# A change to a kernel

A Trainium2 kernel in raw Bass. Each change is traced through the code before it is run; then its result is given, and at the end why.

## The inputs

From the reference program:

~~~python
kernel_name = 'mk_prb_d1_jaxref_r8_17d34e'
~~~

The reference program's inputs, by name, type and shape:

~~~text
L0_attn_hidden_states: float32 [1, 1024, 256]
L0_attn_Wq: float32 [256, 256]
L0_attn_Wk: float32 [256, 256]
L0_attn_Wv: float32 [256, 256]
L0_attn_Wo: float32 [256, 256]
L0_attn_splat_positions: float32 [16, 8, 16]
L0_attn_splat_directions: float32 [16, 8, 16]
L0_attn_splat_log_scales: float32 [16, 8]
L0_attn_splat_log_amplitudes: float32 [16, 8]
L0_attn_directional_strength: float32 []
L0_attn_position_sensitivity: float32 []
L0_attn_gsa_strength: float32 []
L0_ffn_input_ids: int32 [4, 128]
L0_ffn_gate_w: float32 [16, 256]
L0_ffn_gate_b: float32 [16]
L0_ffn_W1: float32 [16, 176, 256]
L0_ffn_W3: float32 [16, 176, 256]
L0_ffn_W2: float32 [16, 256, 176]
L0_ffn_Ws1: float32 [176, 256]
L0_ffn_Ws3: float32 [176, 256]
L0_ffn_Ws2: float32 [256, 176]
~~~

## The kernel

This version passes the check below. Parts that the changes do not touch are left out, as marked.

~~~python
from contextlib import ExitStack
import concourse.bass as bass
from concourse import mybir
def bass_splat_attention_moe_layer(nc, x, wqkvo, positions, directions, log_scales, log_amplitudes,
                                   strength, sensitivity, gsa_gate, gate_w, gate_b,
                                   w13, w2, ws13, ws2, out):
    f32, bf16, u32 = mybir.dt.float32, mybir.dt.bfloat16, mybir.dt.uint32
    ALU, ACT, AX = mybir.AluOpType, mybir.ActivationFunctionType, mybir.AxisListType
    T, D = x.shape
    P = 128
    NT = T // P
    KD = D // P
    H, NS, HD = 16, 8, 16
    E, I, CAP = 16, 176, 128
    I2 = I // 2
    CH = 512
    NC = T // CH
    TC = CH // P
    GH = 2
    NG = H // GH
    NH = NG // 2
    EG = E // NH
    SG = NT // NH
    SPL = 3
    RUNS = [(0, 0, 3, 0), (3, 0, 2, 1), (5, 0, 1, 2)]
    KR = HD * 6
    KS = KR + 2
    NEG = -1.0e30
    DUMP = E * CAP
    EPS = 1e-5
    xn_d = nc.dram_tensor("xn_scratch", (T, D), f32).ap()
    ids_d = nc.dram_tensor("ids_scratch", (DUMP + 2 * T, 1), u32).ap()
    ye_d = nc.dram_tensor("ye_scratch", (E * CAP, D), f32).ap()
    parts_d = [nc.dram_tensor(f"parts_scratch{n}", (H, SPL, HD, T), bf16).ap() for n in range(4)]
    ctx = ExitStack()
    with ctx:
        def sb(name, shape, dt):
            return ctx.enter_context(nc.sbuf_tensor(name, shape, dt))
        def sem(name):
            return ctx.enter_context(nc.semaphore(name))
        acc = sb("acc", [P, NT, D], f32)
        xn = sb("xn", [P, NT, D], f32)
        xnT = sb("xnT", [P, KD, T], f32)
# ... lines 44 to 46 left out
        stage = [sb(f"stage{n}", [KS, 2, GH, T], bf16) for n in range(4)]
        qs, ks, fq, fk = stage
        arena_p = sb("arena_p", [P, 4, 1024], f32)
        arena_o = sb("arena_o", [P, 4, T], f32)
        rest_ = sb("rest", [P, 2, T], f32)
        split = sb("split", [P, 4, SPL, 2, T], bf16)
        sq = split[:, 2:4, :, :, :].rearrange("p a b c t -> p (a b c t)").bitcast(f32)[:, 0:2 * KD * T] \
            .rearrange("p (s m t) -> p s m t", s=2, m=KD)
        qkT = arena_p[:, :, :].rearrange("p (s m) t -> p s m t", s=2)
        feat = arena_o[:, :, :].rearrange("p (s m) t -> p s m t", s=2)
        probs = arena_p[:, :, :].rearrange("p (v s) (h n) -> p v s h n", v=2, h=GH)
        GW = GH * HD
        o_nat = arena_o[:, :, :].rearrange("p a t -> p (a t)")[:, 0:NT * (D + GW)].rearrange("p (n d) -> p n d", d=D + GW)
        oT = rest_
        gath = split[:, :, :, :, :].rearrange("p a b c t -> p (a b c t)").bitcast(f32)[:, 0:2 * NT * D] \
            .rearrange("p (k n d) -> p k n d", k=2, n=NT)
        w13_sb = sb("w13_sb", [P, EG, KD, 2 * I], f32)
# ... lines 64 to 94 left out
        par = sb("par", [P, 24], f32)
# ... lines 96 to 99 left out
        gT = sb("gT", [P, 3, P], f32)
# ... lines 101 to 114 left out
        ps = ctx.enter_context(nc.psum_tensor("ps", [P, 8, CH], f32))
        psb = ps[:, :, :].rearrange("p b n -> p (b n)").bitcast(bf16).rearrange("p (b n) -> p b n", b=8)
        par_in, wqk_in, wvo_in, gate_in, ws_in = (sem(n) for n in ("par_in", "wqk_in", "wvo_in", "gate_in", "ws_in"))
# ... lines 118 to 122 left out
        xn_ready, par_exp, gw_ready, gate_dve, gate_act = (sem(n) for n in ("xn_ready", "par_exp", "gw_ready", "gate_dve", "gate_act"))
        ohs_ready, slots_ready, v_done = sem("ohs_ready"), sem("slots_ready"), sem("v_done")
        first_part, squares, features, parts_ready = sem("first_part"), sem("squares"), sem("features"), sem("parts_ready")
        pro_full = sem("pro_full")
        xn_out, ids0_out, ids_out, ids_in = sem("xn_out"), sem("ids0_out"), sem("ids_out"), sem("ids_in")
        parts_out = [sem(f"parts_out{n}") for n in range(8)]
# ... lines 129 to 138 left out
        th_ready = sem("th_ready")
        ye_out = [sem(f"ye_out{n}") for n in range(EG)]
        gath_in = [sem(f"gath_in{n}") for n in range(NT)]
        y_out = sem("y_out")
        ident_ready, block_ready = sem("ident_ready"), sem("block_ready")
        second_rest, second_part = sem("second_rest"), sem("second_part")
        block = ctx.enter_context(nc.Block())
        PRO = [("xnT", (k, tq)) for tq in range(NC) for k in range(KD)] + [("gate", 0)]
        PRO += [("proj", (s, 0, tc)) for s in range(2) for tc in range(NC)] + [("par", 0)]
        PRO += [("proj", (s, 1, tc)) for s in range(2) for tc in range(NC)]
        PRO += [("cum", 0)]
        PRO += [("feat", (s, tc, w)) for s in range(2) for tc in range(NC) for w in range(2)]
        PRO += [("v", n) for n in range(NT // 2)]
        READER = {"xnT": "act", "par": "dve", "gate": "dve", "proj": "act", "feat": "act", "cum": "dve", "v": "act"}
        PB = 5
        pro_act, pro_dve = sem("pro_act"), sem("pro_dve")
        reads = []
        for n, (kind, _) in enumerate(PRO):
            who = READER[kind]
            reads.append((pro_act if who == "act" else pro_dve, 1 + sum(READER[k] == who for k, _ in PRO[:n])))
        PAIRS = [(ic, 2 * p) for ic in range(NC) for p in range((ic + 1) * TC // 2)]
        NP = len(PAIRS)
        NSLOT = 4 * NP
        max0 = [("max2", (h,)) for h in range(GH)] + [("max", (h, it, 0)) for h in range(GH) for it in range(2, TC)]
        max1 = [("max", (h, it, pc)) for h in range(GH) for it in range(TC, NT) for pc in range(2)]
        def spread(tasks, first, last):
            return [(first + (last + 1 - first) * n // len(tasks), t) for n, t in enumerate(tasks)]
        def slotted(*lists):
            slots = [[] for _ in range(NSLOT)]
            for entries in lists:
                for at, t in entries:
                    slots[at].append(t)
            return slots
        EXPERT, SHARED = ("xT", "gu", "hT", "y"), ("gu", "hT", "y")
# ... lines 173 to 183 left out
        END = [("oT", 1), ("rows", (1, 1)), ("out", (TC, 1)), ("out", (TC + 2, 1))]
        PRE = max0 + [("shift", 0)] + max1 + [("shift", 1)]
        AB = 3
        def banked(plan):
            return [t for slot in plan for t in slot if t[0] != "add"]
        NPRE, N1 = len(PRE), len(banked(PLAN1))
        assert NPRE % AB == 0 and N1 % AB == 0
        before2, at = {}, NPRE + NH * N1
# ... lines 192 to 195 left out
        def place(g, task, phase):
            if phase == 0:
                n = PRE.index(task)
                return 5 + n % AB, n + 1
            if phase == 1:
                n = banked(PLAN1).index(task)
                return 5 + n % AB, g * N1 + (NPRE + n + 1)
            n = before2[g] + (END if g == NG else banked(PLAN2[g])).index(task)
            return 5 + n % AB, n + 1
        def shape_of(ic, jb):
            off = max(0, jb * P - ic * CH)
            return off, jb // TC == ic
        SPLIT_ORDER = [(0, 0), (1, 0), (2, 1), (2, 0), (3, 1), (3, 0), (0, 1), (1, 1)]
        def shape_of(ic, jb):
            off = max(0, jb * P - ic * CH)
            return off, jb // TC == ic
        @block.gpsimd
        def _(pool):
            steps = [0]
            def link(ins):
                steps[0] += 1
                ins.then_inc(pool_step, 1)
                pool.wait_ge(pool_step, steps[0])
            def select(t, op, fill, base, pattern, mult):
                return nc.gpsimd.affine_select(out=t, in_=t, compare_op=op, fill=fill, base=base,
                                               pattern=pattern, channel_multiplier=mult)
# ... lines 222 to 226 left out
            for half in range(2):
# ... lines 228 to 230 left out
                ins.then_inc(block_ready, 1)
                pool.wait_ge(block_ready, half + 1)
            pool.dma_start(ids_d[0:DUMP, :].rearrange("(e c) o -> e (c o)", c=CAP), zero_i[:, :]).then_inc(ids0_out, 16)
            nc.gpsimd.iota(iota_i[:, :, :], [[T, 2], [P, NT]], base=DUMP, channel_multiplier=1)
# ... lines 235 to 264 left out
            def values(g):
                src = v_all[:, :, bass.ds(g * (GH * HD), GH * HD)].rearrange("p n (h d) -> p n h d", h=GH)
                dst = v_st[:, bass.ds(g % 2, 1), :, :, 0:HD].rearrange("p o n h d -> p (o n) h d")
                nc.gpsimd.tensor_copy(dst, src).then_inc(v_ready, 1)
            def gather(g, f, first):
                if not first:
                    pool.wait_ge(aux_full, place(g - 1, ("xT", f), 1)[1])
                    pool.wait_ge(xe_in[f], 16 * g)
                nc.gpsimd.tensor_copy(ids_cur[:, f, :], ids_sb[:, bass.ds(g * EG + f, 1)]).then_inc(pool_ids, 1)
                pool.wait_ge(pool_ids, g * EG + (f + 1))
                pool.nop(nofuse=True)
                nc.gpsimd.indirect_dma_start(
                    out=xe[:, f, :], out_offset=None, in_=xn_d[:, :],
                    in_offset=bass.IndirectOffsetOnAxis(ap=ids_cur[:, f, :], axis=0)).then_inc(xe_in[f], 16)
# ... lines 279 to 283 left out
            with pool.Fori(1, NH) as g:
                for f in range(EG):
                    gather(g, f, False)
                pool.wait_ge(acc_full, g * NC)
                values(g + 1)
            for f in range(EG):
                pool.wait_ge(ye_out[f], 16 * NH)
            for g in range(NH, NG - 1):
                for n in range({NH: NT}.get(g, 0)):
# ... lines 293 to 296 left out
                    if n == 1:
                        pool.wait_ge(acc_full, g * NC)
                        values(g + 1)
                if g > NH:
                    pool.wait_ge(acc_full, g * NC)
                    values(g + 1)
        @block.sync
        def _(sp):
# ... lines 305 to 308 left out
            for w in range(2):
                sp.dma_start(wt[:, w, :, :], w_v[:, w, :, :]).then_inc(wqk_in, 16)
            for w in range(2, 4):
                sp.dma_start(wt[:, w, :, :], w_v[:, w, :, :]).then_inc(wvo_in, 16)
            sp.wait_ge(xn_ready, NT)
            sp.dma_start(xn_d.rearrange("(n p) d -> p n d", p=P), xn[:, :, :]).then_inc(xn_out, 16)
            def parts_to_dram(at):
                n, m = SPLIT_ORDER[at]
                sp.wait_ge(parts_ready, at + 1)
                for s in range(SPL):
                    slot = s if n % 2 == 0 else SPL - 1 - s
                    if n < 2:
                        dst = parts_d[n][m * NS:(m + 1) * NS, slot, :, :]
                    else:
                        dst = parts_d[n][:, slot, m * NS:(m + 1) * NS, :]
                    sp.dma_start(dst, split[:, n, s, m, :]).then_inc(parts_out[at], 16)
            def load_rows(g, pr, n, done):
                for row, qp, num, kp in RUNS:
                    part = qp if n % 2 == 0 else kp
                    src = parts_d[n][bass.ds(g * GH, GH), part:part + num, :, :].rearrange("h s r t -> (s r) h t")
                    sp.dma_start(stage[n][row * HD:(row + num) * HD, pr, :, :], src).then_inc(done[pr], 16)
            def load_qk(g, pr):
                load_rows(g, pr, 0, qk_in)
                load_rows(g, pr, 1, qk_in)
            def load_f(g, pr):
                load_rows(g, pr, 2, f_in)
                load_rows(g, pr, 3, f_in)
            def shift_rows(g, ic, pr, phase):
                sp.wait_ge(aux_free, place(g, ("shift", ic), phase)[1])
                for hl in range(2):
                    for h in range(GH):
                        row = (hl * GH + h) * TC
                        sp.dma_start(qs[KR + hl:KR + hl + 1, pr, h, ic * CH:(ic + 1) * CH],
                                     mT[row:row + TC, ic, :]).then_inc(shift_in[ic], 16)
            parts_to_dram(0)
            parts_to_dram(1)
            for at in range(2):
                sp.wait_ge(parts_out[at], 16 * SPL)
            sp.wait_ge(consts, 1)
            load_qk(0, 0)
            for f in range(EG):
                sp.dma_start(w13_sb[:, f, :, :], w13[f, :, :].rearrange("(k p) i -> p k i", p=P)).then_inc(w_in[f], 16)
                sp.dma_start(w2_sb[:, f, :, :], w2[f, :, :].rearrange("(k p) d -> p k d", p=I2)).then_inc(w_in[f], 16)
            for at in range(2, 6):
                parts_to_dram(at)
            for at in range(2, 6):
                sp.wait_ge(parts_out[at], 16 * SPL)
            load_f(0, 0)
            for ic in range(NC):
                shift_rows(-1, ic, 0, 0)
            for at in range(6, 8):
                parts_to_dram(at)
            for at in range(6, 8):
                sp.wait_ge(parts_out[at], 16 * SPL)
            def expert_out(g, f):
                sp.wait_ge(aux_free, place(g, ("y", f), 1)[1])
                sp.dma_start(ye_d[bass.ds((g * EG + f) * CAP, CAP), :], ye[:, f, :]).then_inc(ye_out[f], 16)
            def expert_in(g, f):
                sp.dma_start(w13_sb[:, f, :, :], w13[bass.ds(g * EG + f, 1), :, :]
                             .rearrange("o (k p) i -> p (o k) i", p=P)).then_inc(w_in[f], 16)
                sp.dma_start(w2_sb[:, f, :, :], w2[bass.ds(g * EG + f, 1), :, :]
                             .rearrange("o (k p) d -> p (o k) d", p=I2)).then_inc(w_in[f], 16)
            def body(g, pr, phase):
                if phase == 1 or g < NG - 1:
                    sp.wait_ge(acc_full, g * NC)
                    load_qk(g + 1, 1 - pr)
                    load_f(g + 1, 1 - pr)
                if phase == 1:
                    for f in range(EG):
                        expert_out(g, f)
                        if isinstance(g, int) and g == NH - 1:
                            if f == 0:
                                sp.dma_start(w13_sb[:, 0, :, :], ws13.rearrange("(k p) i -> p k i", p=P)).then_inc(ws_in, 16)
                                sp.dma_start(w2_sb[:, 0, :, :], ws2.rearrange("(k p) d -> p k d", p=I2)).then_inc(ws_in, 16)
                        else:
                            expert_in(g + 1, f)
                if phase == 1 or g < NG - 1:
                    for ic in range(NC):
                        shift_rows(g, ic, 1 - pr, phase)
            with sp.Fori(0, NH // 2 - 1) as it:
                body(it * 2, 0, 1)
                body(it * 2 + 1, 1, 1)
            body(NH - 2, 0, 1)
            body(NH - 1, 1, 1)
            for g in range(NH, NG):
                body(g, g % 2, 2)
            for g, n in ((NG - 1, 0), (NG - 1, 2), (NG, TC), (NG, TC + 2)):
                sp.wait_ge(aux_free, place(g, ("out", (n, 2 if n < TC else 1)), 2)[1])
                sp.dma_start(out[n * P:(n + 2) * P, :].rearrange("(n p) d -> p n d", p=P), acc[:, n:n + 2, :]).then_inc(y_out, 16)
            sp.wait_ge(y_out, 16 * 4)
        @block.scalar
        def _(act):
            A = nc.scalar.activation
            for dst, src in ((pos[:, :], positions), (dire[:, :], directions), (LS, log_scales), (LA, log_amplitudes)):
                act.dma_start(dst, src).then_inc(par_in, 16)
            for dst, src in ((PS, sensitivity), (DS, strength), (GG, gsa_gate)):
                act.dma_start(dst, src.to_broadcast((P, 1))).then_inc(par_in, 16)
            act.dma_start(gw_sb[:, :, :], gate_w.rearrange("(k p) e -> p k e", p=P)).then_inc(gate_in, 16)
            act.dma_start(gb_sb[:, 0, :], gate_b.to_broadcast((P, E))).then_inc(gate_in, 16)
            act.wait_ge(norm_ready, 1)
            A(NRM, NSQ, ACT.Sqrt).then_inc(norm_root, 1)
            act.wait_ge(var_ready, 1)
            A(vstd[:, 1, :], vstd[:, 0, :], ACT.Sqrt).then_inc(var_root, 1)
            def bank_ready(n):
                act.wait_ge(pro_full, n + 1)
                return ps[:, n % PB, :]
            def evacuate(n):
                kind, a = PRO[n]
                b = bank_ready(n)
                if kind == "xnT":
                    k, tq = a
                    A(xnT[:, k, tq * CH:(tq + 1) * CH], b, ACT.Copy).then_inc(pro_act, 1)
                elif kind == "proj":
                    s, m, tc = a
                    A(qkT[:, s, m, tc * CH:(tc + 1) * CH], b, ACT.Copy).then_inc(pro_act, 1)
                elif kind == "feat":
                    s, tc, w = a
                    A(feat[:, s, w, tc * CH:(tc + 1) * CH], b, ACT.Exp if w == 0 else ACT.Tanh,
                      bias=BG if w == 0 else BD).then_inc(pro_act, 1)
                else:
                    A(v_all[:, 2 * a:2 * a + 2, :].rearrange("p n d -> p (n d)"), b, ACT.Copy).then_inc(v_done, 1)
            def part0(at):
                n, m = SPLIT_ORDER[at]
                src = qkT[:, n, m, :] if n < 2 else feat[:, n - 2, m, :]
                if n < 2:
                    act.wait_ge(pro_act, reads[PRO.index(("proj", (n, m, 1)))][1])
                else:
                    act.wait_ge(features, n - 1)
                A(split[:, n, 0, m, :], src, ACT.Copy, scale=0.25 if n == 0 else 1.0).then_inc(first_part, 1)
            def part1(at):
                n, m = SPLIT_ORDER[at]
                act.wait_ge(second_rest, at + 1)
                A(split[:, n, 1, m, :], rest_[:, at % 2, :], ACT.Copy).then_inc(second_part, 1)
            tasks = [n for n, (k, _) in enumerate(PRO) if READER[k] == "act"]
            for n in tasks[:4]:
                evacuate(n)
            act.wait_ge(par_in, 16 * 7)
            A(IS2, LS, ACT.Exp, scale=-2.0)
            A(AMP, LA, ACT.Exp)
            A(EG_, GG, ACT.Exp, scale=-1.0).then_inc(par_exp, 1)
            act.wait_ge(gate_dve, 1)
            A(g_[2][:, :, :], g_[1][:, :, :], ACT.Exp, scale=-1.0).then_inc(gate_act, 1)
            evacuate(tasks[4])
            act.wait_ge(gate_dve, 2)
            A(g_[4][:, :, :], g_[3][:, :, :], ACT.Ln).then_inc(gate_act, 1)
            evacuate(tasks[5])
            act.wait_ge(gate_dve, 3)
            A(g_[10][:, :, :], g_[11][:, :, :], ACT.Sqrt).then_inc(gate_act, 1)
            evacuate(tasks[6])
            evacuate(tasks[7])
            part0(0)
            part0(1)
            for n in tasks[8:12]:
                evacuate(n)
            part1(0)
            part1(1)
            act.wait_ge(gw_ready, 1)
            for n in tasks[12:20]:
                evacuate(n)
            for at in range(2, 8, 2):
                part0(at)
                part0(at + 1)
                if at == 2:
                    for n in tasks[20:]:
                        evacuate(n)
                part1(at)
                part1(at + 1)
            act.wait_ge(parts_ready, 8)
            def body(g, plan, phase):
                for p, (ic, jb) in enumerate(PAIRS):
                    for turn in range(4):
                        var, s = divmod(turn, 2)
                        ready, done = (std_ready, std_exp) if var == 0 else (gsa_ready, gsa_exp)
                        off, _ = shape_of(ic, jb + s)
                        act.wait_ge(ready, g * (2 * NP) + (2 * p + s + 1))
                        A(probs[:, var, s, :, off:CH], ps[:, 1 + 2 * s:3 + 2 * s, off:CH], ACT.Exp).then_inc(done, 1)
                        for t in plan[4 * p + turn]:
                            if t[0] == "gu":
                                bank, count = place(g, t, phase)
                                act.wait_ge(aux_full, count)
                                A(th[:, :], ps[:, bank, 0:I], ACT.Tanh, scale=0.5).then_inc(th_ready, 1)
            with act.Fori(0, NH) as g:
                body(g, PLAN1, 1)
# ... lines 492 to 494 left out
        def _(pe):
            M = nc.tensor.matmul
            pe.wait_ge(ident_ready, 1)
            def take(n):
                if n >= PB:
                    s, c = reads[n - PB]
                    if PRO[n - PB][0] == "v":
                        s = v_done
                    pe.wait_ge(s, c)
                return ps[:, n % PB, :]
            for n, (kind, a) in enumerate(PRO):
# ... lines 506 to 512 left out
                elif kind == "par":
                    pe.wait_ge(gw_ready, 1)
                    for w in range(3):
                        last = nc.tensor.transpose(b[:, w * P:(w + 1) * P], gwide[:, w, :], ident[:, :])
                elif kind == "gate":
                    pe.wait_ge(gate_in, 32)
                    pe.wait_ge(pro_act, KD * NC)
                    for t in range(NT):
                        for k in range(KD):
                            last = M(b[:, t * E:(t + 1) * E], xnT[:, k, t * P:(t + 1) * P], gw_sb[:, k, :],
                                     start=k == 0, stop=k == KD - 1)
                elif kind == "proj":
                    s, m, tc = a
                    pe.wait_ge(wqk_in, 32)
                    for k in range(KD):
                        last = M(b, wt[:, s, k, m * P:(m + 1) * P], xnT[:, k, tc * CH:(tc + 1) * CH],
                                 start=k == 0, stop=k == KD - 1)
                elif kind == "feat":
                    s, tc, w = a
                    pe.wait_ge(pro_dve, 2)
                    pe.wait_ge(squares, 4)
                    for m in range(KD):
                        half = slice(64 * m, 64 * m + 64)
                        cols = slice(tc * CH, (tc + 1) * CH)
                        if w == 0:
                            M(b[half, :], gT[:, 0, half], sq[:, s, m, cols], start=True, stop=False)
                            last = M(b[half, :], gT[:, 1, half], qkT[:, s, m, cols], start=False, stop=True)
                        else:
                            last = M(b[half, :], gT[:, 2, half], qkT[:, s, m, cols], start=True, stop=True)
                elif kind == "cum":
                    pe.wait_ge(ohs_ready, 1)
                    pe.wait_ge(consts, 1)
# ... lines 545 to 549 left out
                else:
                    pe.wait_ge(wvo_in, 32)
                    for i in range(2):
                        for k in range(KD):
                            last = M(b[:, i * D:(i + 1) * D], xnT[:, k, (2 * a + i) * P:(2 * a + i + 1) * P],
                                     wt[:, 2, k, :], start=k == 0, stop=k == KD - 1)
                last.then_inc(pro_full, 1)
            def aux(g, t, phase, pr):
                kind, a = t
# ... lines 559 to 578 left out
                elif kind == "shift":
                    pe.wait_ge(mhl_ready, (g + 1) * NC + (a + 1))
                    ins = nc.tensor.transpose(psb[0:2 * GH * TC, bank, 0:P],
                                              mhl[:, a, :, :].rearrange("p s c -> p (s c)"), ident_b[:, :])
# ... lines 583 to 604 left out
                elif kind == "oT":
                    pe.wait_ge(acc_free, g * NC + (2 if a == 1 else 3))
                    for i in range(TC):
                        ins = nc.tensor.transpose(b[:, i * P:(i + 1) * P], pv_sb[:, i * P:(i + 1) * P], ident[:, :])
                elif kind == "rows":
                    k, tq = a
                    pe.wait_ge(o_ready, NH * NC + 1 if k == 0 else NG * NC + tq)
                    for i in range(TC):
                        ins = nc.tensor.transpose(b[:, i * P:(i + 1) * P], o_nat[:, tq * TC + i, GW + k * P:GW + (k + 1) * P], ident[:, :])
# ... lines 614 to 645 left out
            def splat(g, pr, p, s):
                ic, jb = PAIRS[p]
                off, _ = shape_of(ic, jb + s)
                pe.wait_ge(std_exp, g * (2 * NP) + (2 * p + s + 1))
                for h in range(GH):
                    ins = M(ps[:, 1 + 2 * s + h, off:CH], fk[:, pr, h, (jb + s) * P:(jb + s + 1) * P],
                            fq[:, pr, h, ic * CH + off:(ic + 1) * CH], start=False, stop=True,
                            skip_group_check=True)
                ins.then_inc(gsa_ready, 1)
            def pv(g, pr, p, s):
                ic, jb = PAIRS[p]
                off, _ = shape_of(ic, jb + s)
                if jb + s == 0:
                    pe.wait_ge(acc_free, g * NC + (ic + 1))
                    pe.wait_ge(v_ready, g + 1)
                pe.wait_ge(gsa_exp, g * (2 * NP) + (2 * p + s + 1))
# ... lines 662 to 667 left out
                if end:
                    ins.then_inc(acc_full, 1)
            def body(g, pr, plan, phase, half):
                nxt = half + pr
                last = phase == 2 and g == NG - 1
                def slot(n):
                    for t in plan[n]:
                        if t[0] in ("max", "max2"):
                            pe.wait_ge(qk_in[1 - pr], (nxt + 1) * 96)
                        aux(g, t, phase, 1 - pr)
                pe.wait_ge(f_in[pr], (half + 1) * 96)
                for p in range(NP):
                    slot(4 * p)
                    splat(g, pr, p, 0)
                    slot(4 * p + 1)
                    splat(g, pr, p, 1)
                    slot(4 * p + 2)
                    for s in range(2):
                        pv(g, pr, p, s)
                        if p + 1 < NP:
                            std(g, pr, p + 1, s)
                        elif not last:
                            if s == 0:
                                pe.wait_ge(qk_in[1 - pr], (nxt + 1) * 96)
                            std(g + 1, 1 - pr, 0, s)
                        if s == 0:
                            slot(4 * p + 3)
            pe.wait_ge(pro_act, reads[len(PRO) - NT // 2 - 1][1])
            pe.wait_ge(v_done, NT // 2)
            std(0, 0, 0, 0)
# ... lines 698 to 706 left out
        def _(dve):
            V = nc.vector
            steps, base = [0], [0]
            def link(ins):
                steps[0] += 1
                ins.then_inc(dve_step, 1)
                dve.wait_ge(dve_step, base[0] + steps[0])
            def tt(out, a, b, op):
                return V.tensor_tensor(out, a, b, op)
            dve.wait_ge(par_in, 16 * 7)
            tt(tmp16[:, 0, :], dire[:, :], dire[:, :], ALU.mult)
            link(tt(tmp16[:, 1, :], pos[:, :], pos[:, :], ALU.mult))
            V.reduce_sum(PP, tmp16[:, 1, :], AX.X)
            V.reduce_sum(NSQ, tmp16[:, 0, :], AX.X).then_inc(norm_ready, 1)
            for t in range(NT):
                dve.wait_ge(x_in[t // TC], 16)
# ... lines 723 to 730 left out
            for t in range(NT):
                V.tensor_scalar(xn[:, t, :], acc[:, t, :], mv[:, t, 0:1], vstd[:, 0, t:t + 1],
                                ALU.subtract, ALU.mult).then_inc(xn_ready, 1)
            dve.wait_ge(norm_root, 1)
            dve.wait_ge(par_exp, 1)
# ... lines 736 to 753 left out
            link(V.reduce_sum(PD, tmp16[:, 0, :], AX.X))
            V.tensor_scalar(blendw[:, 3:4], blendw[:, 2:3], 1.0, None, ALU.mult)
            V.tensor_scalar(blendw[:, 0:1], blendw[:, 2:3], -1.0, 1.0, ALU.mult, ALU.add)
            V.tensor_scalar(blendw[:, 1:2], blendw[:, 2:3], -1.0, 1.0, ALU.mult, ALU.add)
            V.tensor_scalar(BD, PD, -1.0, None, ALU.mult).then_inc(gw_ready, 1)
            n = PRO.index(("gate", 0))
            dve.wait_ge(pro_full, n + 1)
            flat = ps[:, n % PB, 0:NT * E].rearrange("p (n e) -> p n e", e=E)
            G = [g[:, :, :] for g in g_]
            R = [r_[:, n, :] for n in range(16)]
            def row(r):
                return r.unsqueeze(2).to_broadcast((P, NT, E))
            V.tensor_copy(G[0], flat).then_inc(pro_dve, 1)
            dve.wait_ge(pro_dve, 1)
            V.scalar_tensor_tensor(out=G[1], in0=G[0], scalar=-1.0, in1=G[0], op0=ALU.mult, op1=ALU.max).then_inc(gate_dve, 1)
            V.tensor_scalar(G[5], G[0], 0.0, None, ALU.max)
            dve.wait_ge(gate_act, 1)
            V.tensor_scalar(G[3], G[2], 1.0, None, ALU.add).then_inc(gate_dve, 1)
            dve.wait_ge(gate_dve, 2)
# ... lines 773 to 776 left out
            link(tt(G[9], G[7], G[2], ALU.mult))
            link(tt(G[8], G[8], G[2], ALU.mult))
            dve.wait_ge(gate_act, 2)
            link(tt(G[8], G[8], G[4], ALU.mult))
            link(tt(G[8], G[8], G[9], ALU.add))
            tt(G[11], G[8], G[5], ALU.add).then_inc(gate_dve, 1)
            dve.wait_ge(gate_act, 3)
            link(tt(G[11], G[10], gb_sb[:, :, :].to_broadcast((P, NT, E)), ALU.add))
            choose, score, oh = G[11], G[10], [G[2], G[5]]
            dve.wait_ge(consts, 1)
            for k in range(2):
                link(V.reduce_max(R[0], choose, AX.X))
                link(tt(G[1], choose, row(R[0]), ALU.is_ge))
                link(tt(G[1], G[1], iota_r[:, :, :], ALU.mult))
                link(V.reduce_max(R[1], G[1], AX.X))
                link(tt(oh[k], G[1], row(R[1]), ALU.is_equal))
                if k == 0:
                    link(V.scalar_tensor_tensor(out=choose, in0=oh[0], scalar=NEG, in1=choose, op0=ALU.mult, op1=ALU.add))
                link(tt(G[1], oh[k], score, ALU.mult))
                link(V.reduce_sum(R[2 + k], G[1], AX.X))
            tt(ohs[:, :, :], oh[0], oh[1], ALU.add).then_inc(ohs_ready, 1)
            link(tt(R[4], R[2], R[3], ALU.add))
            link(V.reciprocal(R[5], R[4]))
            def slots():
                n = PRO.index(("cum", 0))
                dve.wait_ge(pro_full, n + 1)
                V.tensor_copy(G[7], ps[:, n % PB, 0:NT * E].rearrange("p (n e) -> p n e", e=E)).then_inc(pro_dve, 1)
                dve.wait_ge(pro_dve, 3)
                link(tt(G[8], G[7], iota_s[:, :, :], ALU.add))
                for k in range(2):
                    tt(G[9], oh[k], G[7], ALU.mult)
                    link(tt(G[1], oh[k], G[8], ALU.mult))
                    V.reduce_sum(R[6], G[9], AX.X)
                    link(V.reduce_sum(R[7], G[1], AX.X))
                    link(V.tensor_scalar(R[8], R[6], float(CAP), None, ALU.is_lt))
                    tt(R[9], R[2 + k], R[5], ALU.mult)
                    tt(R[10], R[7], R[8], ALU.mult)
                    link(tt(R[11], R[7], dump[:, k, :], ALU.subtract))
                    tt(pairw[:, k, :], R[9], R[8], ALU.mult)
                    V.tensor_copy(gidx[:, k, :], R[10])
                    link(tt(R[12], R[11], R[8], ALU.mult))
                    link(tt(R[13], R[12], dump[:, k, :], ALU.add))
                    V.tensor_copy(sidx[:, k, :], R[13]).then_inc(slots_ready, 1)
            def part_pair(at0):
                for at in (at0, at0 + 1):
                    n, m = SPLIT_ORDER[at]
                    src = qkT[:, n, m, :] if n < 2 else feat[:, n - 2, m, :]
                    dve.wait_ge(first_part, at + 1)
                    if at >= 2:
                        dve.wait_ge(parts_ready, at - 1)
                    V.scalar_tensor_tensor(out=rest_[:, at % 2, :], in0=src, scalar=0.25 if n == 0 else 1.0,
                                           in1=split[:, n, 0, m, :], op0=ALU.mult, op1=ALU.subtract).then_inc(second_rest, 1)
                for at in (at0, at0 + 1):
                    n, m = SPLIT_ORDER[at]
                    dve.wait_ge(second_rest, at + 1)
                    dve.wait_ge(second_part, at + 1)
                    tt(split[:, n, 2, m, :], rest_[:, at % 2, :], split[:, n, 1, m, :], ALU.subtract).then_inc(parts_ready, 1)
            n = PRO.index(("par", 0))
            dve.wait_ge(pro_full, n + 1)
            V.tensor_copy(gT[:, :, :].rearrange("p w c -> p (w c)"), ps[:, n % PB, 0:3 * P]).then_inc(pro_dve, 1)
            part_pair(0)
            for s in range(2):
                for m in range(KD):
                    dve.wait_ge(pro_act, reads[PRO.index(("proj", (s, m, 1)))][1])
                    tt(sq[:, s, m, :], qkT[:, s, m, :], qkT[:, s, m, :], ALU.mult).then_inc(squares, 1)
            slots()
            for s in range(2):
                dve.wait_ge(pro_act, reads[PRO.index(("feat", (s, 1, 1)))][1])
                gs, dr = feat[:, s, 0, :], feat[:, s, 1, :]
                if s == 0:
                    link(V.scalar_tensor_tensor(out=dr, in0=gs, scalar=C2, in1=dr, op0=ALU.mult, op1=ALU.mult))
                    V.tensor_scalar(gs, gs, C1, None, ALU.mult).then_inc(features, 1)
                else:
                    tt(dr, gs, dr, ALU.mult).then_inc(features, 1)
            for at0 in range(2, 8, 2):
                part_pair(at0)
            V.memset(mx[:, :, :, :, :], 0.0).then_inc(acc_free, 1)
            dve.wait_ge(acc_free, 1)
            def aux(g, t, phase):
                kind, a = t
                if kind == "add":
                    k, n = a
# ... lines 859 to 868 left out
                elif kind == "max":
# ... lines 870 to 872 left out
                    if t == max0[-1] or t == max1[-1]:
# ... lines 874 to 881 left out
                        link(V.tensor_copy(mhl[:, ic, 0, :], m32))
                        tt(mhl[:, ic, 1, :], m32, mhl[:, ic, 0, :], ALU.subtract).then_inc(mhl_ready, 1)
                elif kind == "shift":
                    if phase:
# ... lines 886 to 914 left out
                elif kind == "rows":
                    k, tq = a
                    V.tensor_copy(oT[:, k, tq * CH:(tq + 1) * CH], b).then_inc(aux_free, 1)
                else:
                    n, k = a
# ... lines 920 to 922 left out
            def evac(g, ic):
                dve.wait_ge(acc_full, g * NC if ic == 1 else g * NC + 1)
                V.tensor_copy(pv_sb[:, :], ps[:, 0, :]).then_inc(acc_free, 1)
            for t in PRE:
                aux(-1, t, 0)
            V.memset(ps[:, 0, :], 1.0).then_inc(acc_one, 1)
            dve.wait_ge(acc_one, 1)
            def body(g, plan, phase):
                for n in range(NSLOT):
                    if n == 0:
                        evac(g, 1)
                    if n == 8:
                        evac(g, 0)
                    for t in plan[n]:
                        aux(g, t, phase)
            LINKS0 = steps[0]
            LINKS = sum({"gu": 1, "oT": 2}.get(t[0], 0) + (2 if t == max0[-1] else 3 if t == max1[-1] else 0) for t in banked(PLAN1))
# ... lines 940 to 950 left out
_INS = ["x", "wqkvo", "positions", "directions", "log_scales", "log_amplitudes", "strength", "sensitivity",
        "gsa_gate", "gate_w", "gate_b", "w13", "w2", "ws13", "ws2"]
def kernel(**inputs):
# ... lines 954 to 957 left out
    def a(name):
        return np.asarray(inputs[name])
    def c(v):
        return np.ascontiguousarray(v)
# ... lines 962 to 983 left out
    for name in _INS:
        v = c(laid[name])
        arrays[f"in_{name}_dram"] = v
        args.append(nc.dram_tensor(f"in_{name}_dram", v.shape, mb.dt.from_np(v.dtype), kind="ExternalInput").ap())
    out = nc.dram_tensor("out_dram", (x.shape[1], x.shape[2]), mb.dt.from_np(x.dtype), kind="ExternalOutput").ap()
# ... lines 989 to 992 left out
~~~

## The check

Each version is built for the chip and then run in the instruction-level simulator with its race detector on. The run must end, and the outputs must be finite and agree with the reference within bounds. A version can fail by a data race, a semaphore race, a deadlock, NaN or inf, wrong values, a read of memory that it has not written, or a refusal by the build. The simulator fills memory that was never written with NaN and refuses most reads of bytes that still belong to an earlier tile.

## Change 1, to the kernel above

~~~diff
--- before.py
+++ after.py
@@ -50,8 +50,8 @@
         arena_o = sb("arena_o", [P, 4, T], f32)
         rest_ = sb("rest", [P, 2, T], f32)
         split = sb("split", [P, 4, SPL, 2, T], bf16)
-        sq = split[:, 2:4, :, :, :].rearrange("p a b c t -> p (a b c t)").bitcast(f32)[:, 0:2 * KD * T] \
-            .rearrange("p (s m t) -> p s m t", s=2, m=KD)
+        sq = [split[:, 2 + s, :, :, :].rearrange("p b c t -> p (b c t)").bitcast(f32)[:, 0:KD * T]
+              .rearrange("p (m t) -> p m t", m=KD) for s in range(2)]
         qkT = arena_p[:, :, :].rearrange("p (s m) t -> p s m t", s=2)
         feat = arena_o[:, :, :].rearrange("p (s m) t -> p s m t", s=2)
         probs = arena_p[:, :, :].rearrange("p (v s) (h n) -> p v s h n", v=2, h=GH)
@@ -143,11 +143,13 @@
         ident_ready, block_ready = sem("ident_ready"), sem("block_ready")
         second_rest, second_part = sem("second_rest"), sem("second_part")
         block = ctx.enter_context(nc.Block())
-        PRO = [("xnT", (k, tq)) for tq in range(NC) for k in range(KD)] + [("gate", 0)]
-        PRO += [("proj", (s, 0, tc)) for s in range(2) for tc in range(NC)] + [("par", 0)]
+        PRO = [("xnT", (k, tq)) for tq in range(NC) for k in range(KD)]
+        PRO += [("proj", (0, 0, tc)) for tc in range(NC)] + [("gate", 0)]
+        PRO += [("proj", (1, 0, tc)) for tc in range(NC)] + [("par", 0)]
         PRO += [("proj", (s, 1, tc)) for s in range(2) for tc in range(NC)]
+        PRO += [("feat", (0, tc, w)) for tc in range(NC) for w in range(2)]
         PRO += [("cum", 0)]
-        PRO += [("feat", (s, tc, w)) for s in range(2) for tc in range(NC) for w in range(2)]
+        PRO += [("feat", (1, tc, w)) for tc in range(NC) for w in range(2)]
         PRO += [("v", n) for n in range(NT // 2)]
         READER = {"xnT": "act", "par": "dve", "gate": "dve", "proj": "act", "feat": "act", "cum": "dve", "v": "act"}
         PB = 5
@@ -205,7 +207,7 @@
         def shape_of(ic, jb):
             off = max(0, jb * P - ic * CH)
             return off, jb // TC == ic
-        SPLIT_ORDER = [(0, 0), (1, 0), (2, 1), (2, 0), (3, 1), (3, 0), (0, 1), (1, 1)]
+        SPLIT_ORDER = [(0, 0), (1, 0), (0, 1), (1, 1), (2, 1), (2, 0), (3, 1), (3, 0)]
         def shape_of(ic, jb):
             off = max(0, jb * P - ic * CH)
             return off, jb // TC == ic
@@ -349,17 +351,13 @@
             for f in range(EG):
                 sp.dma_start(w13_sb[:, f, :, :], w13[f, :, :].rearrange("(k p) i -> p k i", p=P)).then_inc(w_in[f], 16)
                 sp.dma_start(w2_sb[:, f, :, :], w2[f, :, :].rearrange("(k p) d -> p k d", p=I2)).then_inc(w_in[f], 16)
-            for at in range(2, 6):
+            for at in range(2, 8):
                 parts_to_dram(at)
-            for at in range(2, 6):
+            for at in range(2, 8):
                 sp.wait_ge(parts_out[at], 16 * SPL)
             load_f(0, 0)
             for ic in range(NC):
                 shift_rows(-1, ic, 0, 0)
-            for at in range(6, 8):
-                parts_to_dram(at)
-            for at in range(6, 8):
-                sp.wait_ge(parts_out[at], 16 * SPL)
             def expert_out(g, f):
                 sp.wait_ge(aux_free, place(g, ("y", f), 1)[1])
                 sp.dma_start(ye_d[bass.ds((g * EG + f) * CAP, CAP), :], ye[:, f, :]).then_inc(ye_out[f], 16)
@@ -375,6 +373,8 @@
                     load_f(g + 1, 1 - pr)
                 if phase == 1:
                     for f in range(EG):
+                        if f == EG // 2:
+                            shift_rows(g, 0, 1 - pr, phase)
                         expert_out(g, f)
                         if isinstance(g, int) and g == NH - 1:
                             if f == 0:
@@ -383,7 +383,7 @@
                         else:
                             expert_in(g + 1, f)
                 if phase == 1 or g < NG - 1:
-                    for ic in range(NC):
+                    for ic in range(1 if phase == 1 else 0, NC):
                         shift_rows(g, ic, 1 - pr, phase)
             with sp.Fori(0, NH // 2 - 1) as it:
                 body(it * 2, 0, 1)
@@ -439,40 +439,55 @@
                 n, m = SPLIT_ORDER[at]
                 act.wait_ge(second_rest, at + 1)
                 A(split[:, n, 1, m, :], rest_[:, at % 2, :], ACT.Copy).then_inc(second_part, 1)
+            def square(s, m):
+                act.wait_ge(pro_act, reads[PRO.index(("proj", (s, m, 1)))][1])
+                A(sq[s][:, m, :], qkT[:, s, m, :], ACT.Square).then_inc(squares, 1)
             tasks = [n for n, (k, _) in enumerate(PRO) if READER[k] == "act"]
-            for n in tasks[:4]:
-                evacuate(n)
             act.wait_ge(par_in, 16 * 7)
             A(IS2, LS, ACT.Exp, scale=-2.0)
             A(AMP, LA, ACT.Exp)
             A(EG_, GG, ACT.Exp, scale=-1.0).then_inc(par_exp, 1)
+            for n in tasks[:6]:
+                evacuate(n)
+            part0(0)
             act.wait_ge(gate_dve, 1)
             A(g_[2][:, :, :], g_[1][:, :, :], ACT.Exp, scale=-1.0).then_inc(gate_act, 1)
-            evacuate(tasks[4])
+            evacuate(tasks[6])
             act.wait_ge(gate_dve, 2)
             A(g_[4][:, :, :], g_[3][:, :, :], ACT.Ln).then_inc(gate_act, 1)
-            evacuate(tasks[5])
+            evacuate(tasks[7])
+            part0(1)
             act.wait_ge(gate_dve, 3)
             A(g_[10][:, :, :], g_[11][:, :, :], ACT.Sqrt).then_inc(gate_act, 1)
-            evacuate(tasks[6])
-            evacuate(tasks[7])
-            part0(0)
-            part0(1)
-            for n in tasks[8:12]:
+            part1(0)
+            evacuate(tasks[8])
+            evacuate(tasks[9])
+            square(0, 0)
+            square(0, 1)
+            part1(1)
+            evacuate(tasks[10])
+            evacuate(tasks[11])
+            square(1, 0)
+            square(1, 1)
+            part0(2)
+            part0(3)
+            act.wait_ge(gw_ready, 1)
+            for n in tasks[12:16]:
                 evacuate(n)
-            part1(0)
-            part1(1)
-            act.wait_ge(gw_ready, 1)
-            for n in tasks[12:20]:
+            part1(2)
+            part1(3)
+            for n in tasks[16:20]:
                 evacuate(n)
-            for at in range(2, 8, 2):
-                part0(at)
-                part0(at + 1)
-                if at == 2:
-                    for n in tasks[20:]:
-                        evacuate(n)
-                part1(at)
-                part1(at + 1)
+            part0(4)
+            part0(5)
+            part1(4)
+            part1(5)
+            part0(6)
+            part0(7)
+            for n in tasks[20:]:
+                evacuate(n)
+            part1(6)
+            part1(7)
             act.wait_ge(parts_ready, 8)
             def body(g, plan, phase):
                 for p, (ic, jb) in enumerate(PAIRS):
@@ -524,18 +539,19 @@
                 elif kind == "proj":
                     s, m, tc = a
                     pe.wait_ge(wqk_in, 32)
+                    pe.wait_ge(pro_act, KD * (tc + 1))
                     for k in range(KD):
                         last = M(b, wt[:, s, k, m * P:(m + 1) * P], xnT[:, k, tc * CH:(tc + 1) * CH],
                                  start=k == 0, stop=k == KD - 1)
                 elif kind == "feat":
                     s, tc, w = a
                     pe.wait_ge(pro_dve, 2)
-                    pe.wait_ge(squares, 4)
+                    pe.wait_ge(squares, 2 * s + 2)
                     for m in range(KD):
                         half = slice(64 * m, 64 * m + 64)
                         cols = slice(tc * CH, (tc + 1) * CH)
                         if w == 0:
-                            M(b[half, :], gT[:, 0, half], sq[:, s, m, cols], start=True, stop=False)
+                            M(b[half, :], gT[:, 0, half], sq[s][:, m, cols], start=True, stop=False)
                             last = M(b[half, :], gT[:, 1, half], qkT[:, s, m, cols], start=False, stop=True)
                         else:
                             last = M(b[half, :], gT[:, 2, half], qkT[:, s, m, cols], start=True, stop=True)
@@ -713,6 +729,19 @@
                 dve.wait_ge(dve_step, base[0] + steps[0])
             def tt(out, a, b, op):
                 return V.tensor_tensor(out, a, b, op)
+            def rest_of(at):
+                n, m = SPLIT_ORDER[at]
+                src = qkT[:, n, m, :] if n < 2 else feat[:, n - 2, m, :]
+                dve.wait_ge(first_part, at + 1)
+                if at >= 2:
+                    dve.wait_ge(parts_ready, at - 1)
+                V.scalar_tensor_tensor(out=rest_[:, at % 2, :], in0=src, scalar=0.25 if n == 0 else 1.0,
+                                       in1=split[:, n, 0, m, :], op0=ALU.mult, op1=ALU.subtract).then_inc(second_rest, 1)
+            def third_of(at):
+                n, m = SPLIT_ORDER[at]
+                dve.wait_ge(second_rest, at + 1)
+                dve.wait_ge(second_part, at + 1)
+                tt(split[:, n, 2, m, :], rest_[:, at % 2, :], split[:, n, 1, m, :], ALU.subtract).then_inc(parts_ready, 1)
             dve.wait_ge(par_in, 16 * 7)
             tt(tmp16[:, 0, :], dire[:, :], dire[:, :], ALU.mult)
             link(tt(tmp16[:, 1, :], pos[:, :], pos[:, :], ALU.mult))
@@ -757,12 +786,13 @@
             V.tensor_scalar(blendw[:, 1:2], blendw[:, 2:3], -1.0, 1.0, ALU.mult, ALU.add)
             V.tensor_scalar(BD, PD, -1.0, None, ALU.mult).then_inc(gw_ready, 1)
             n = PRO.index(("gate", 0))
-            dve.wait_ge(pro_full, n + 1)
             flat = ps[:, n % PB, 0:NT * E].rearrange("p (n e) -> p n e", e=E)
             G = [g[:, :, :] for g in g_]
             R = [r_[:, n, :] for n in range(16)]
             def row(r):
                 return r.unsqueeze(2).to_broadcast((P, NT, E))
+            rest_of(0)
+            dve.wait_ge(pro_full, n + 1)
             V.tensor_copy(G[0], flat).then_inc(pro_dve, 1)
             dve.wait_ge(pro_dve, 1)
             V.scalar_tensor_tensor(out=G[1], in0=G[0], scalar=-1.0, in1=G[0], op0=ALU.mult, op1=ALU.max).then_inc(gate_dve, 1)
@@ -780,6 +810,9 @@
             link(tt(G[8], G[8], G[4], ALU.mult))
             link(tt(G[8], G[8], G[9], ALU.add))
             tt(G[11], G[8], G[5], ALU.add).then_inc(gate_dve, 1)
+            rest_of(1)
+            dve.wait_ge(pro_full, PRO.index(("par", 0)) + 1)
+            V.tensor_copy(gT[:, :, :].rearrange("p w c -> p (w c)"), ps[:, PRO.index(("par", 0)) % PB, 0:3 * P]).then_inc(pro_dve, 1)
             dve.wait_ge(gate_act, 3)
             link(tt(G[11], G[10], gb_sb[:, :, :].to_broadcast((P, NT, E)), ALU.add))
             choose, score, oh = G[11], G[10], [G[2], G[5]]
@@ -794,6 +827,8 @@
                     link(V.scalar_tensor_tensor(out=choose, in0=oh[0], scalar=NEG, in1=choose, op0=ALU.mult, op1=ALU.add))
                 link(tt(G[1], oh[k], score, ALU.mult))
                 link(V.reduce_sum(R[2 + k], G[1], AX.X))
+                if k == 0:
+                    third_of(0)
             tt(ohs[:, :, :], oh[0], oh[1], ALU.add).then_inc(ohs_ready, 1)
             link(tt(R[4], R[2], R[3], ALU.add))
             link(V.reciprocal(R[5], R[4]))
@@ -817,29 +852,12 @@
                     link(tt(R[12], R[11], R[8], ALU.mult))
                     link(tt(R[13], R[12], dump[:, k, :], ALU.add))
                     V.tensor_copy(sidx[:, k, :], R[13]).then_inc(slots_ready, 1)
-            def part_pair(at0):
-                for at in (at0, at0 + 1):
-                    n, m = SPLIT_ORDER[at]
-                    src = qkT[:, n, m, :] if n < 2 else feat[:, n - 2, m, :]
-                    dve.wait_ge(first_part, at + 1)
-                    if at >= 2:
-                        dve.wait_ge(parts_ready, at - 1)
-                    V.scalar_tensor_tensor(out=rest_[:, at % 2, :], in0=src, scalar=0.25 if n == 0 else 1.0,
-                                           in1=split[:, n, 0, m, :], op0=ALU.mult, op1=ALU.subtract).then_inc(second_rest, 1)
-                for at in (at0, at0 + 1):
-                    n, m = SPLIT_ORDER[at]
-                    dve.wait_ge(second_rest, at + 1)
-                    dve.wait_ge(second_part, at + 1)
-                    tt(split[:, n, 2, m, :], rest_[:, at % 2, :], split[:, n, 1, m, :], ALU.subtract).then_inc(parts_ready, 1)
-            n = PRO.index(("par", 0))
-            dve.wait_ge(pro_full, n + 1)
-            V.tensor_copy(gT[:, :, :].rearrange("p w c -> p (w c)"), ps[:, n % PB, 0:3 * P]).then_inc(pro_dve, 1)
-            part_pair(0)
-            for s in range(2):
-                for m in range(KD):
-                    dve.wait_ge(pro_act, reads[PRO.index(("proj", (s, m, 1)))][1])
-                    tt(sq[:, s, m, :], qkT[:, s, m, :], qkT[:, s, m, :], ALU.mult).then_inc(squares, 1)
+            third_of(1)
+            rest_of(2)
+            rest_of(3)
             slots()
+            third_of(2)
+            third_of(3)
             for s in range(2):
                 dve.wait_ge(pro_act, reads[PRO.index(("feat", (s, 1, 1)))][1])
                 gs, dr = feat[:, s, 0, :], feat[:, s, 1, :]
@@ -848,8 +866,10 @@
                     V.tensor_scalar(gs, gs, C1, None, ALU.mult).then_inc(features, 1)
                 else:
                     tt(dr, gs, dr, ALU.mult).then_inc(features, 1)
-            for at0 in range(2, 8, 2):
-                part_pair(at0)
+                rest_of(4 + 2 * s)
+                rest_of(5 + 2 * s)
+                third_of(4 + 2 * s)
+                third_of(5 + 2 * s)
             V.memset(mx[:, :, :, :, :], 0.0).then_inc(acc_free, 1)
             dve.wait_ge(acc_free, 1)
             def aux(g, t, phase):
~~~

### Trace

1. The hunks, in order.
- `sq` becomes a list of two f32 views, one in `split[:, 2]` and one in `split[:, 3]`.
- `PRO` is reordered: gate after proj (0,0), and cum between the two feat groups. This moves the banks `n % PB` and the counts in `reads`.
- `SPLIT_ORDER` puts (0,1),(1,1) at positions 2 and 3.
- SP prologue: parts 2..7 are stored and awaited before `load_f`.
- SP `body`: `shift_rows(g, 0, ...)` moves before `expert_out(g, 2)` in phase 1, and the tail loop starts at 1 there.
- ACT: new order, and `square` writes `sq` and increments `squares`.
- PE: proj waits on `pro_act, KD * (tc + 1)`; feat waits on `squares, 2 * s + 2`.
- DVE: `rest_of` and `third_of` replace `part_pair`; the gT copy moves up; the squaring goes.

2. Sizes. `arena_p` `[P, 4, 1024]` holding qkT gives T = 1024. `place`'s tables are left out, but E = 16, NG = 8, NH = 4 and EG = 4 follow, with NT = 8 and NC = 2. The indexing `xnT[:, k, ...]` with `sq` over KD, and m in 0..1, gives KD = 2. `split[:, 2 + s]` holds 3·2·1024 = 6144 bf16 = 3072 f32, and `0:KD * T` takes 2048 of them. So `sq[s]` covers parts 0 and 1 of `split[:, 2 + s]` and stays in bounds. No space is added.

3. The new `PRO` by hand: xnT 0–3; proj (0,0) 4,5; gate 6; proj (1,0) 7,8; par 9; proj (0,1) 10,11; proj (1,1) 12,13; feat 0 14–17; cum 18; feat 1 19–22; v 23–26. `pro_act` reads: xnT 1–4, proj 5–12, feat 13–20. `pro_dve`: gate 1, par 2, cum 3. DVE issues the gate copy, then gT, then the cum copy, so its increments match. ACT evacuates tasks 0–23 in ascending order, so its counts match too.

4. Does bank reuse still wait on the right reader? n = 11 (bank 1, gate's) waits `pro_dve` 1; n = 14 (bank 4, par's) waits 2; n = 18 waits `pro_act` 12; n = 23 (bank 3, cum's) waits `pro_dve` 3. n = 26 waits on n = 21, a feat, count 19. The v branch of `take` is not reached. Every reuse is covered.

5. proj now precedes gate, whose `pe.wait_ge(pro_act, KD * NC)` used to cover xnT. proj (0,0,0) at n = 4 needs tq = 0, both k. xnT runs tq outer, so count 2 covers it; tc = 1 waits 4. `KD * (tc + 1)` gives 2 and 4, which restores that order.

6. Deadlock, first stretch. ACT takes `par_in` 112 before evacuating; those DMAs are ACT's own, issued earlier, so `par_exp` simply comes sooner. Tasks 0–5 need only xn and the weights. `part0(0)` makes `first_part` 1, which DVE's `rest_of(0)` awaits; that sits after `gw_ready`, so par is not held. Gate n = 6 needs nothing from that DVE step. `gate_dve` 1, Exp, task 6, `gate_dve` 2, Ln, task 7, `part0(1)` follow; DVE gives `gate_dve` 3 before it waits in `rest_of(1)`, and ACT reaches `part0(1)` before it waits for 3. The par wait `pro_full` 10 needs `pro_act` 5 at n = 9. No cycle here.

7. Middle stretch. DVE's `third_of(0)` stands before `ohs_ready` and needs `second_part` 1. ACT's `part1(0)` comes right after Sqrt and needs `second_rest` 1, already given. `third_of(1)` needs `part1(1)`, after tasks 8, 9 and two squares; n = 10 and 11 need `pro_act` 6 and `pro_dve` 1. `ohs_ready` has been given by then. `rest_of(2)` needs `part0(2)`, after tasks 10, 11 (n = 12, 13: `pro_act` 7, 8). cum at n = 18 sits behind feat 0, which needs `pro_dve` 2 and `squares` 2; both come before `slots()` waits for `pro_full` 19. n = 17 needs `pro_act` 11 and cum 12, both proj. ACT's `part1(2)` needs `second_rest` 3, given before `slots()`. Closed.

8. Last stretch. `part0(4)` waits `features` 1; DVE reaches it after `third_of(3)`, with `second_part` 4 coming from ACT before tasks 16–19. DVE's wait for feat (0,1,1) is count 16. `rest_of(4)`, `rest_of(5)` pair with `part0(4)`, `part0(5)`; then `part1` and `third_of` alternate. `part0(6)` waits `features` 2, after `third_of(5)`, which needs `part1(5)`, earlier on ACT. v at n = 23 needs only `pro_dve` 3. It ends with `parts_ready` 8.

9. Can the part writes overrun `sq`? `part0(4)` writes `split[:, 2, 0, 1]`, inside `sq[0]`. It waits `features` 1, which follows `pro_act` 16, the evacuation of all feat 0 matmuls. So the PE reads are over. For `sq[1]`, `features` 2 follows `pro_act` 20. Parts 0–3 lie in `split[:, 0:2]`, apart from both. With the old joint view, `sq` of s = 1 began inside `split[:, 2]`; the two lists remove that overlap.

10. `square` reads qkT, written by ACT: it waits for proj (s, m, 1), 6, 10, 8, 12, and the (s, m, 0) counts lie below each. All `squares` increments come from ACT in the order (0,0),(0,1),(1,0),(1,1). The Trainium skill, on the TensorE page, has ScalarE as strict FIFO, and one engine counting means 2 names both s = 0 writes. Square is listed among its functions and is an SBUF-to-SBUF f32 operation; values agree closely.

11. `rest_` slots: `rest_of(2)` waits `parts_ready` 1, set by `third_of(0)`, which itself waited `second_part` 1, so both readers of slot 0 are done. `rest_of(4)` waits 3, `rest_of(7)` waits 6. Does `rest_of(5)` read gs unordered after the in-place scale? It waits `first_part` 6, and ACT gave that only after `features` 1. dr of s = 0 is linked; s = 1 goes through `features` 2. The Trainium skill warns that DVE drain does not make same-engine read-after-write safe, but semaphores stand here.

12. SP prologue. `load_qk(0, 0)` needs heads 0 and 1, m = 0: positions 0 and 1, unchanged. `load_f` needs n = 2, 3, both m: now positions 4–7, all awaited. Positions 2, 3 are awaited too, before any later `load_qk`. Nothing in the prologue on DVE, ACT or PE needs `f_in`, so `parts_ready` 8 arrives.

13. The moved shift. EG // 2 = 2, so shift 0 is issued once in phase 1 and the tail does shift 1; phase 2 keeps both. If `aux_free` for shift 0 came later than y 2 in PLAN1 (left out), `expert_out(2)` would only wait longer. The delayed transfers, `ye` stores and w13/w2 for g+1, are for the next group, and `ws_in` goes out at f = 0. Rows KR, KR+1 differ from `load_rows`' 0..95, and the `acc_full` wait that frees the stage stays ahead. Middle g and g = 3 give the same. It closes.

14. qkT shares `arena_p` with probs; ACT waits `parts_ready` 8 before its body. `LINKS0 = steps[0]` is recomputed, and `rest_of`/`third_of` do not link. Declarations are left out, so aliases of `g_`, `gwide` or `wt` with `split` or `rest_` cannot be ruled out; nothing printed shows one.

15. Weighing: the riskiest new access is the ACT `square` into split storage later overwritten by `part0(4)` and `part0(6)`, closed by `act.wait_ge(features, n - 1)`. No fault shows in orders, counts or banks. The forecast is a pass, with the hidden aliases as the remaining doubt.

Verdict before the run: it passes the check (chance of passing: 84 in 100).

### Result

The version passed the check.

## Why change 1 passed

A near version failed with a data race:

~~~text
RaceCondition: Single-core race (core 0)
READ(xnT) without proper synchronization with prior op WRITE(xnT) which is Activation instruction #15, but this READ is only synchronized with Activation instructions through #11.
Prior Instruction I-675 : ACT Activation wait:S[pro_full]>=1 out=[dt.float32@xnT_set:[[2048, 128], [1, 512]]] in=[dt.float32@ps_set:[[4096, 128], [1, 512]], 0, 1, 0] func=ActivationFunctionType.Copy  update:S[pro_act]++1
[cut]
~~~

From that version to this one:

~~~diff
--- before.py
+++ after.py
@@ -540,4 +540,5 @@
                     s, m, tc = a
                     pe.wait_ge(wqk_in, 32)
+                    pe.wait_ge(pro_act, KD * (tc + 1))
                     for k in range(KD):
                         last = M(b, wt[:, s, k, m * P:(m + 1) * P], xnT[:, k, tc * CH:(tc + 1) * CH],
~~~

The place that could most easily have broken is PE's first `proj` read of `xnT`. The change puts `("proj", (0, 0, tc))` at n = 4 and 5, ahead of `gate` at n = 6. In the passing kernel before it, gate stood first and its `pe.wait_ge(pro_act, KD * NC)` protected every later `proj`. Gate's wait now comes too late. At n = 4, `take` waits for nothing, since `n >= PB` is false. At n = 5 it waits only for `pro_act` 1, while that matmul reads the tq = 1 columns, written at counts 3 and 4.

The line that keeps it right is `pe.wait_ge(pro_act, KD * (tc + 1))`: 2 for tc = 0, 4 for tc = 1.

The near version lacks exactly that line. Its message names the earlier write, I-675, an ACT Copy into `xnT` waiting `pro_full>=1`, so PRO entry 0. The reader is not named; likely it is n = 4, the one `proj` that PE reaches there before any printed wait on `pro_act`, as `wqk_in` orders only the weights.

The deciding rule comes from the code and the message: a read on another engine needs a wait that covers the write. The Trainium skill says the same of engines, which synchronise only through semaphores. The near version on a chip: not run.

The trace in hindsight. The forecast was right. Step 5 decided it, with counts 2 and 4.

False: step 6, "Tasks 0–5 need only xn and the weights"; PE also waits `ident_ready` 1, and n = 4, 5 need `pro_act` 2 and 4. Step 8, v "needs only `pro_dve` 3"; it also waits `wvo_in` 32. Step 13, delayed `ye` stores "are for the next group"; `expert_out(g, f)` stores group g's rows, and Pool awaits `ye_out` at `16 * NH`. None of the three changes the verdict.

Step 13 rests on the unprinted PLAN1, step 12's claim about `f_in` on lines left out of PE, and step 14 on unseen declarations. The pass settles these doubts for the simulator.

To carry over. When tasks on one engine's list are reordered, check which waits the earlier task made on behalf of the later ones, and that each moved reader still comes, on its engine, after a wait that covers the writes it needs.
